# A change to a kernel

A Trainium2 kernel in raw Bass. Each change is traced through the code before it is run; then its result is given, and at the end why.

## The inputs

From the reference program:

~~~python
kernel_name = 'mk_sandwich_d1_jaxref_r8_9686e9'
~~~

The reference program's inputs, by name, type and shape:

~~~text
L0_attn_x: float32 [16, 512, 128]
L0_attn_norm_w: float32 [128]
L0_attn_norm_b: float32 [128]
L0_attn_in_proj_w: float32 [128, 512]
L0_attn_conv_w: float32 [256, 4]
L0_attn_conv_b: float32 [256]
L0_attn_x_proj_w: float32 [256, 160]
L0_attn_dt_proj_w: float32 [128, 256]
L0_attn_dt_proj_b: float32 [256]
L0_attn_A_log: float32 [256, 16]
L0_attn_D_param: float32 [256]
L0_attn_out_proj_w: float32 [256, 128]
L0_ffn_router_weight: float32 [16, 128]
L0_ffn_router_bias: float32 [16]
L0_ffn_gate_proj_bias: float32 [16, 256]
L0_ffn_up_proj_bias: float32 [16, 256]
L0_ffn_down_proj_bias: float32 [16, 128]
L0_ffn_gate_proj_blocks: uint8 [16, 256, 64]
L0_ffn_gate_proj_scales: uint8 [16, 256, 4]
L0_ffn_up_proj_blocks: uint8 [16, 256, 64]
L0_ffn_up_proj_scales: uint8 [16, 256, 4]
L0_ffn_down_proj_blocks: uint8 [16, 128, 128]
L0_ffn_down_proj_scales: uint8 [16, 128, 8]
~~~

## The kernel

This version passes the check below. Parts that the changes do not touch are left out, as marked.

~~~python
# ... lines 1 to 3 stand in the diff
F32, BF16, I32, U32, U8 = (mybir.dt.float32, mybir.dt.bfloat16, mybir.dt.int32,
                           mybir.dt.uint32, mybir.dt.uint8)
F8 = mybir.dt.float8e4
ALU = mybir.AluOpType
ACT = mybir.ActivationFunctionType
AX = mybir.AxisListType
P = 128
NB, L, DM = 16, 512, 128
DI, NS, TAPS = 256, 16, 4
HALF = DI // P
JT = L // P
TOKENS = NB * L
NE, FI, TOPK = 16, 256, 4
FH = FI // P
EPS = 1e-5
GATE_MAX, SIG_SCALE = 7.0, 1.702
TILE = 256
REGION = TOKENS + TILE
NT = TOKENS * TOPK // TILE + NE
ROW = 3 * DM + 4
ID, WEIGHT = 3 * DM // 2, 3 * DM // 2 + 1
NO_TOKEN = 1 << 20
CHUNKS, CW = 12, 1024
def build(nc, x, norm_w, norm_b, in_w, conv_w, conv_b, xp_w, dt_w, dt_b, a_log, d_par, out_w,
          rt_w, rt_b, g_bias, u_bias, d_bias, g_blk, g_scl, u_blk, u_scl, d_blk, d_scl, out):
    rows_d = nc.dram_tensor("expert_rows", ((NE + 1) * REGION, ROW // 2), U32).ap()
    yk_d = nc.dram_tensor("expert_out", (TOKENS * TOPK, DM), F32).ap()
    x1_d = nc.dram_tensor("x_mid", (NB, L, DM), F32).ap()
    with ExitStack() as ctx:
        def sb(name, shape, dt=F32):
            return ctx.enter_context(nc.sbuf_tensor(name, shape, dt))
        keep = dict(
            ident=sb("ident", [P, P]), identb=sb("identb", [P, P], BF16),
            w_all=sb("w_all", [P, CHUNKS * CW], BF16),
            bg=sb("bg", [P, NE * FH]), bu=sb("bu", [P, NE * FH]),
            wx=sb("wx", [P, 2 * DI]), wc=sb("wc", [P, TAPS, DI]),
            xpw=sb("xpw", [P, HALF, P + 2 * NS]), xpw3=sb("xpw3", [P, HALF, 3, 2 * NS]),
            dtw=sb("dtw", [P, DI]), ow=sb("ow", [P, HALF, DM]), a_neg=sb("a_neg", [P, HALF, NS]),
            nw=sb("nw", [P, 1]), nbias=sb("nbias", [P, 1]), cb=sb("cb", [P, HALF]),
            dtb=sb("dtb", [P, HALF]), dpar=sb("dpar", [P, HALF]), rtw=sb("rtw", [P, NE]),
            rtb=sb("rtb", [P, NE]), sel=sb("sel", [96, 2 * NS, P], BF16),
            tri=sb("tri", [P, P], BF16), onesb=sb("onesb", [P, P], BF16),
            eps_col=sb("eps_col", [P, 1]), one_col=sb("one_col", [P, 1]), dg=sb("dg", [P, HALF, P]),
            tab_e=sb("tab_e", [1, NT], I32), tab_r=sb("tab_r", [1, NT], I32),
            hs_wd=sb("hs_wd", [P, 4 * HALF * L]),
            cs_bd=sb("cs_bd", [P, 4 * L]),
            base=sb("base", [P, NE]), ebase=sb("ebase", [P, NE]), iota_e=sb("iota_e", [P, NE]),
        )
        setup_phase(nc, keep, g_blk, g_scl, u_blk, u_scl, d_blk, d_scl, g_bias, u_bias, norm_w,
                    norm_b, in_w, conv_w, conv_b, xp_w, dt_w, dt_b, a_log, d_par, out_w, rt_w,
# ... lines 54 to 57 left out
def setup_phase(nc, keep, g_blk, g_scl, u_blk, u_scl, d_blk, d_scl, g_bias, u_bias, norm_w,
                norm_b, in_w, conv_w, conv_b, xp_w, dt_w, dt_b, a_log, d_par, out_w, rt_w, rt_b):
    ident, identb, w_all = keep["ident"], keep["identb"], keep["w_all"]
    with ExitStack() as ctx:
        def sb(name, shape, dt=F32):
            return ctx.enter_context(nc.sbuf_tensor(name, shape, dt))
        def sem(name):
            return ctx.enter_context(nc.semaphore(name))
# ... lines 66 to 75 left out
        loaded, loaded_g, loaded_u, loaded_d, made, link, quant, turned, stored = (
            sem(n) for n in ("loaded", "loaded_g", "loaded_u", "loaded_d", "made", "link",
                             "quant", "turned", "stored"))
        w_in, a_exp, sel_made = sem("w_in"), sem("a_exp"), sem("sel_made")
# ... lines 80 to 83 left out
        def _(sp):
            for m, (blk, scl, done) in enumerate(((g_blk, g_scl, loaded_g),
                                                  (u_blk, u_scl, loaded_u))):
                for h in range(FH):
                    dst = codes_w[:, m * CB:(m + 1) * CB].rearrange(
                        "p (e h c) -> p e h c", e=NE, h=FH)[:, :, h, :]
                    sp.dma_start(dst, blk[:, h * P:(h + 1) * P, :].rearrange("e p c -> p e c")
                                 ).then_inc(done, 16)
                    dst = scl_w[:, m * 32:(m + 1) * 32].rearrange(
                        "p (e h c) -> p e h c", e=NE, h=FH)[:, :, h, :]
                    sp.dma_start(dst, scl[:, h * P:(h + 1) * P, :].rearrange("e p c -> p e c"),
                                 allow_slow_non_contiguous=True).then_inc(done, 16)
# ... lines 96 to 99 left out
            for dst, src in ((keep["bg"], g_bias), (keep["bu"], u_bias)):
                for h in range(FH):
                    sp.dma_start(dst[:].rearrange("p (e h) -> p e h", h=FH)[:, :, h:h + 1],
# ... lines 103 to 122 left out
        def _(pool):
# ... lines 124 to 133 left out
            nc.gpsimd.tensor_scalar(keep["ebase"][:], keep["iota_e"][:], float(REGION), None,
                                    ALU.mult).then_inc(made, 1)
# ... lines 136 to 143 left out
            for part in range(3):
                pool.wait_ge(sel_made, 2 + part)
                nc.gpsimd.affine_select(out=sel[:], in_=sel[:], compare_op=ALU.not_equal,
                                        fill=1.0, base=-32 * part, pattern=[[-1, 2 * NS], [0, P]],
                                        channel_multiplier=1).then_inc(sel_made, 1)
            nc.gpsimd.affine_select(out=tri[:], in_=tri[:], compare_op=ALU.is_ge, fill=1.0,
                                    base=0, pattern=[[-1, P]], channel_multiplier=1)
        @block.vector
        def _(dve):
            words = [loaded_g, loaded_u, loaded_d]
            W = 4 * CB // 4
            steps = 0
            def step(ins):
                ins.then_inc(link, 1)
            for m in range(3):
                dve.wait_ge(words[m], 16 * LOADS[m])
                w = codes_w[:, m * W:(m + 1) * W]
                lo, hi = (t[:].bitcast(U32)[:, m * W:(m + 1) * W] for t in (lo8, hi8))
                if m:
                    dve.wait_ge(link, steps)
                tmp = [part[:, i, 0:W] for i in range(4)]
                step(nc.vector.tensor_scalar(tmp[0], w, 0x07070707, 2, ALU.bitwise_and,
                                             ALU.logical_shift_left))
                step(nc.vector.tensor_scalar(tmp[1], w, 0x08080808, 4, ALU.bitwise_and,
                                             ALU.logical_shift_left))
                step(nc.vector.tensor_scalar(tmp[2], w, 2, 0x1c1c1c1c, ALU.logical_shift_right,
                                             ALU.bitwise_and))
                step(nc.vector.tensor_scalar(tmp[3], w, 0x80808080, None, ALU.bitwise_and))
                sc = scl32[:, m * 128:(m + 1) * 128]
                step(nc.vector.tensor_copy(sc, scl8[:, m * 128:(m + 1) * 128]))
                dve.wait_ge(link, steps + 4)
                step(nc.vector.tensor_tensor(lo, tmp[0], tmp[1], ALU.bitwise_or))
                step(nc.vector.tensor_tensor(hi, tmp[2], tmp[3], ALU.bitwise_or))
                dve.wait_ge(link, steps + 5)
                step(nc.vector.tensor_scalar(sc, sc, 23, None, ALU.logical_shift_left))
                steps += 8
                dve.wait_ge(link, steps)
                for c in range(4 * m, 4 * m + 4):
                    u = c % 2
                    if c >= 2:
                        dve.wait_ge(turned, c - 1)
                    pair = wq[:, u, :].rearrange("p (b k t) -> p b k t", k=16, t=2)
                    scale = scl32[:, c * 32:(c + 1) * 32].bitcast(F32).rearrange(
                        "p (b o) -> p b o", o=1).to_broadcast([P, 32, 16])
                    for t, src in enumerate((lo8, hi8)):
                        last = nc.vector.tensor_tensor(
                            pair[:, :, :, t],
                            src[:, c * CB:(c + 1) * CB].bitcast(F8).rearrange(
                                "p (b k) -> p b k", k=16), scale, ALU.mult)
# ... lines 193 to 198 stand in the diff
                                        ALU.mult)
            for h in range(HALF):
                nc.vector.tensor_copy(
                    keep["xpw3"][:, h],
                    keep["xpw"][:, h:h + 1, P:].to_broadcast([P, 3, 2 * NS]))
            dve.wait_ge(made, 3)
            for h in range(HALF):
                nc.vector.tensor_scalar(keep["dg"][:, h], ident[:], keep["dpar"][:, h:h + 1],
                                        None, ALU.mult)
            dve.wait_ge(a_exp, 1)
            nc.vector.tensor_scalar(keep["a_neg"][:], keep["a_neg"][:], -1.0, None, ALU.mult)
        @block.tensor
        def _(pe):
            pe.wait_ge(made, 3)
            for c in range(CHUNKS):
                u = c % 2
                pe.wait_ge(quant, c + 1)
                if c >= 2:
                    pe.wait_ge(stored, c - 1)
                for t in range(CW // P):
                    last = nc.tensor.transpose(wps[u][:, t * P:(t + 1) * P],
                                               wq[:, u, t * P:(t + 1) * P], identb[:])
                last.then_inc(turned, 1)
        @block.scalar
        def _(act):
            for c in range(CHUNKS):
                act.wait_ge(turned, c + 1)
                nc.scalar.activation(w_all[:, c * CW:(c + 1) * CW], wps[c % 2][:], ACT.Copy,
                                     scale=64.0).then_inc(stored, 1)
            act.wait_ge(w_in, NW * 16)
            nc.scalar.activation(keep["a_neg"][:], keep["a_neg"][:], ACT.Exp).then_inc(a_exp, 1)
def mamba_phase(nc, keep, x, d_bias, rows_d, x1_d):
    ident, identb = keep["ident"], keep["identb"]
    base, iota_e = keep["base"], keep["iota_e"]
    RING = 4
    AHEAD = 2
    LAG = 3
    with ExitStack() as ctx:
        def sb(name, shape, dt=F32):
            return ctx.enter_context(nc.sbuf_tensor(name, shape, dt))
        def bank(name):
            return ctx.enter_context(nc.psum_tensor(name, [P, 512], F32))
        def sem(name):
            return ctx.enter_context(nc.semaphore(name))
        wx, wc, xpw, xpw3, dtw, ow, a_neg, nw, nbias, cb, dtb, dg, rtw, rtb = (
            keep[n] for n in ("wx", "wc", "xpw", "xpw3", "dtw", "ow", "a_neg", "nw", "nbias",
                              "cb", "dtb", "dg", "rtw", "rtb"))
        sel, tri, onesb, eps_col, one_col = (keep[n] for n in ("sel", "tri", "onesb", "eps_col",
                                                               "one_col"))
# ... lines 248 to 257 left out
        xa = sb("xa", [P, JT, DM])
# ... lines 259 to 263 left out
        hn = sb("hn", [P, JT, DM])
# ... lines 265 to 272 left out
        dA = sb("dA", [P, RING, HALF * L])
        dBu = sb("dBu", [P, 2, HALF * L])
        cs = keep["cs_bd"][:].rearrange("p (r l) -> p r l", r=RING)
        hs = keep["hs_wd"][:].rearrange("p (r l) -> p r l", r=RING)
        hc = sb("hc", [P, RING, HALF * L])
        xb = sb("xb", [P, JT, DM])
        y2 = sb("y2", [P, HALF * L])
        o = sb("o", [P, JT, DM])
# ... lines 281 to 285 left out
        x1s = sb("x1s", [P, JT, DM])
        xn = sb("xn", [P, JT, DM])
        xnT = sb("xnT", [P, L])
        rest = sb("rest", [P, JT, DM])
# ... lines 290 to 305 left out
        spans = dict(cmp=NT * NE, ti=NT, ef=NT, valid=NT, rowf=NT, cnt=NE, cnti=NE, ntile=NE,
# ... lines 307 to 316 left out
        bdf, bdr = hc_free[0:96, 0:NE * DM], hc_free[0:96, NE * DM:2 * NE * DM]
        bdm = az[:].bitcast(BF16)[0:96, :]
        bds = keep["cs_bd"][:].bitcast(BF16)[0:96, 0:NE * DM]
# ... lines 320 to 331 left out
        S = {n: sem(n) for n in names}
# ... lines 333 to 343 left out
        def early(b, k):
            return isinstance(b, int) and b < k
# ... lines 346 to 352 left out
        def _(sp):
            def load_x(b, dst, done):
                sp.dma_start(dst[:], x[bass.ds(b, 1)].rearrange("a (j p) c -> p (a j) c", p=P)
                             ).then_inc(S[done], 16)
            def store_x1(b):
                sp.wait_ge(S["x1_ready"], b + 1)
                sp.dma_start(x1_d[bass.ds(b, 1)].rearrange("a (j p) c -> p (a j) c", p=P), x1s[:]
# ... lines 360 to 374 left out
            sp.dma_start(bdf, d_bias.rearrange("(o e) h -> o (e h)", o=1).to_broadcast(
                [96, NE * DM])).then_inc(S["bd_in"], 16)
            sp.wait_ge(S["pad_made"], 2)
            sp.wait_ge(S["end_ready"], 1)
            with sp.Fori(0, NE) as e:
                end = sp.value_load(endi[0:1, bass.ds(e, 1)], min_val=0,
                                    max_val=NE * REGION - TILE)
                sp.dma_start(rows_d[bass.ds(end, TILE), :].rearrange("(p s) c -> p s c", s=2),
                             pad.bitcast(U32)).then_inc(S["padded"], 16)
            sp.dma_start(rows_d[NE * REGION:NE * REGION + TILE, :].rearrange(
# ... lines 385 to 388 left out
        def _(act):
            def exp_ln_tables():
                nc.scalar.preload_act_table_set("natural_log_exp_and_others")
            def pre_r1(b, p):
                act.wait_ge(S["var_ready"], b + 1)
                nc.scalar.activation(lnv[:], mv[:, p, :, 1], ACT.Ln, bias=eps_col[:]
                                     ).then_inc(S["rs_act"], 1)
                act.wait_ge(S["rs_act"], 2 * b + 1)
                nc.scalar.activation(r1[:, p], lnv[:], ACT.Exp, scale=-0.5
                                     ).then_inc(S["r1_ready"], 1)
            def pre_r2(b, p):
                act.wait_ge(S["q_ready"], b + 1)
                nc.scalar.activation(lnv[:], qv[:], ACT.Ln, bias=eps_col[:]
                                     ).then_inc(S["rs_act"], 1)
                act.wait_ge(S["rs_act"], 2 * b + 2)
                nc.scalar.activation(r2[:], lnv[:], ACT.Exp, scale=-0.5
                                     ).then_inc(S["r2_ready"], 1)
            def normal(dst, src, r, mr, done):
                for j in range(JT):
                    last = nc.scalar.activation(dst[:, j, :], src[:, j, :], ACT.Identity,
                                                scale=r[:, j:j + 1], bias=mr[:, j:j + 1])
                last.then_inc(done, 1)
# ... lines 411 to 420 left out
            def pre_hT(b, p):
                act.wait_ge(S["hT_ps"], b + 1)
                nc.scalar.activation(hT[:, TAPS - 1:], pP[:], ACT.Identity, scale=nw[:],
                                     bias=nbias[:]).then_inc(S["hT_ready"], 1)
            def pre_xs(b, p, h):
# ... lines 426 to 428 left out
                nc.scalar.activation(lin[:, 0, h], pP[:], ACT.Identity,
                                     bias=cb[:, h:h + 1]).then_inc(S["xs_ready"], 1)
            def pre_res(b, p, h):
                act.wait_ge(S["res_ps"], 2 * b + h + 1)
                nc.scalar.activation(lin[:, 1, h], pP[:], ACT.Copy
                                     ).then_inc(S["sres_ready"], 1)
            def pre_silu(b, p):
# ... lines 436 to 439 left out
                nc.scalar.activation(xsr[:, p], lin[:], ACT.Silu).then_inc(S["silu_ready"], 1)
                exp_ln_tables()
            def pre_dr(b, p):
                act.wait_ge(S["dr_ps"], b + 1)
                nc.scalar.activation(dr[:], pP[:], ACT.Copy).then_inc(S["dr_ready"], 1)
            def pre_z(b, p, h):
# ... lines 446 to 448 left out
                nc.scalar.activation(zt[:, h * L:(h + 1) * L], pP[:], ACT.Identity,
                                     bias=dtb[:, h:h + 1]).then_inc(S["z_ready"], 1)
            def pre_bc(b, p):
# ... lines 452 to 454 left out
                nc.scalar.activation(bcf[:], pP[0:96, :], ACT.Copy)
                nc.scalar.activation(bcs[:, p], pP[0:96, :], ACT.Copy
# ... lines 457 to 460 left out
            def pre_softplus_exp(b, p):
                act.wait_ge(S["pre_act"], 2 * b + 1)
                nc.scalar.activation(az[:], az[:], ACT.Exp, scale=-1.0
                                     ).then_inc(S["pre_act"], 1)
            def pre_softplus_ln(b, p):
                act.wait_ge(S["pre_act"], 2 * b + 2)
                nc.scalar.activation(az[:], az[:], ACT.Ln, bias=one_col[:]
                                     ).then_inc(S["ln_ready"], 1)
            def decay(b, p, n):
# ... lines 470 to 472 left out
                if not early(g, RING):
                    act.wait_ge(S["h_done"], g - RING + 1)
                buf = dA[:, n % RING]
                nc.scalar.activation(buf[:, 0:L], delta[:, p, 0:L], ACT.Exp,
                                     scale=a_neg[:, 0, n:n + 1])
                nc.scalar.activation(buf[:, L + 1:], delta[:, p, L + 1:], ACT.Exp,
                                     scale=a_neg[:, 1, n:n + 1]).then_inc(S["da_ready"], 1)
            def copy_c(b, p, n):
                g = b * NS + n
                act.wait_ge(S["c_ps"], g + 1)
                if not early(g, RING):
                    act.wait_ge(S["hc_ready"], g - RING + 1)
                nc.scalar.activation(cs[:, n % RING], pC[n % 2][:], ACT.Copy
                                     ).then_inc(S["cs_ready"], 1)
            def post_rstd(b, ready, v, l, r, done, k):
                act.wait_ge(ready, b + 1)
                nc.scalar.activation(l[:], v[:, :, 1], ACT.Ln, bias=eps_col[:]
                                     ).then_inc(S["post_act"], 1)
                act.wait_ge(S["post_act"], POST_ACT * b + k)
                nc.scalar.activation(r[:], l[:], ACT.Exp, scale=-0.5).then_inc(done, 1)
            def post_xnT(b, p):
                act.wait_ge(S["xnT_ps"], b + 1)
                nc.scalar.activation(xnT[:], pQ[:], ACT.Copy).then_inc(S["xnT_ready"], 1)
            def post_hi(b, p):
# ... lines 497 to 499 left out
                nc.scalar.activation(rows[:, p, :, 0:DM], xn[:], ACT.Copy
                                     ).then_inc(S["rhi_ready"], 1)
            def post_rank(b):
# ... lines 503 to 505 left out
                nc.scalar.activation(rk[:], pQ[:, 0:(JT + 1) * NE], ACT.Copy
                                     ).then_inc(S["rk_done"], 1)
            def post_mid(b, p):
                act.wait_ge(S["rr_ready"], b + 1)
                nc.scalar.activation(rows[:, p, :, DM:2 * DM], rest[:], ACT.Copy
# ... lines 511 to 588 left out
            nc.scalar.activation(keep["hs_wd"][:], keep["w_all"][:, 8 * CW:], ACT.Copy)
            act.wait_ge(S["bd_in"], 16)
            nc.scalar.activation(bds, bdf, ACT.Copy).then_inc(S["bdh_ready"], 1)
        @block.gpsimd
        def _(pool):
            def scaled_state(b, n):
# ... lines 595 to 597 left out
                if not early(g, RING):
                    pool.wait_ge(S["hc_used"], g - RING + 1)
                nc.gpsimd.tensor_tensor(
                    hc[:, n % RING].rearrange("p (h l) -> p h l", h=HALF),
                    hs[:, n % RING].rearrange("p (h l) -> p h l", h=HALF),
                    cs[:, n % RING].rearrange("p (o l) -> p o l", o=1).to_broadcast([P, HALF, L]),
                    ALU.mult).then_inc(S["hc_ready"], 1)
            def scatter(b, p, k, j):
                words = rows[:].bitcast(U32)[:, p]
                if j == 0:
                    if k == 0:
                        pool.wait_ge(S["rows_ready"], b + 1)
                        pool.wait_ge(S["slots_ready"], b + 1)
                        pool.sem_inc(S["passed"], 1)
                        nc.gpsimd.tensor_copy(words[:, :, ID], idb[:]).then_inc(S["meta"], 1)
                    else:
                        pool.wait_ge(S["sc_done"], b * 256 + 64 * k)
                        pool.sem_inc(S["passed"], 1)
                        nc.gpsimd.tensor_scalar(words[:, :, ID], words[:, :, ID], 1, None,
                                                ALU.add).then_inc(S["meta"], 1)
                    nc.gpsimd.tensor_copy(words[:, :, WEIGHT].bitcast(F32), wts[:, p, :, k]
                                          ).then_inc(S["meta"], 1)
                    pool.wait_ge(S["meta"], b * META + 2 * k + 2)
                    pool.sem_inc(S["passed"], 1)
                    if k == TOPK - 1:
                        nc.gpsimd.tensor_scalar(idb[:], idb[:], TOPK * L, None, ALU.add
                                                ).then_inc(S["meta"], 1)
                c = j * TOPK + k
                nc.gpsimd.indirect_dma_start(
                    rows_d, bass.IndirectOffsetOnAxis(ap=slu[:, p, c:c + 1], axis=0),
# ... lines 628 to 646 left out
            nc.gpsimd.iota(T["ti"], [[1, NT]], base=0, channel_multiplier=0,
# ... lines 648 to 654 left out
        def _(dve):
            def stats(src, sts, chain, at):
# ... lines 657 to 659 left out
                dve.sem_inc(S["passed"], 1)
            def aggregate(m, sts, done):
                for j in range(JT):
                    last = nc.vector.bn_aggr(m[:, j, :], sts[:, j, :])
                last.then_inc(done, 1)
            def normal(dst, src, m, r, last_sem):
                for j in range(JT):
                    last = nc.vector.tensor_scalar(dst[:, j, :], src[:, j, :], m[:, j, 0:1],
                                                   r[:, j:j + 1], ALU.subtract, ALU.mult)
# ... lines 669 to 675 left out
            def pre_q(b, p):
                dve.wait_ge(S["r1_ready"], b + 1)
                nc.vector.tensor_tensor(qv[:], mv[:, p, :, 1], r1[:, p], ALU.mult
                                        ).then_inc(S["pre"], 1)
                dve.wait_ge(S["pre"], b * PRE + 5)
                nc.vector.tensor_tensor(qv[:], qv[:], r1[:, p], ALU.mult
                                        ).then_inc(S["q_ready"], 1)
            def pre_norm(b, p):
# ... lines 684 to 686 left out
                nc.vector.tensor_tensor(r12[:], r1[:, p], r2[:], ALU.mult
                                        ).then_inc(S["pre"], 1)
                dve.wait_ge(S["pre"], b * PRE + 6)
                nc.vector.scalar_tensor_tensor(m12[:], mv[:, p, :, 0], -1.0, r12[:], ALU.mult,
                                               ALU.mult).then_inc(S["m12_ready"], 1)
# ... lines 692 to 701 left out
            def pre_delta(b, p):
                dve.wait_ge(S["ln_ready"], b + 1)
                nc.vector.scalar_tensor_tensor(delta[:, p], zt[:], 0.0, az[:], ALU.max, ALU.add
                                               ).then_inc(S["delta_ready"], 1)
                dve.wait_ge(S["delta_ready"], b + 1)
                nc.vector.tensor_tensor(du[:, p].rearrange("p h l -> p (h l)"), delta[:, p],
                                        xs[:, p].rearrange("p h l -> p (h l)"), ALU.mult
                                        ).then_inc(S["du_ready"], 1)
            def drive(b, p, n):
# ... lines 711 to 716 left out
                nc.vector.tensor_tensor(
                    dBu[:, n % 2].rearrange("p (h l) -> p h l", h=HALF), du[:, p],
                    pB[n % 2][:].rearrange("p (o l) -> p o l", o=1).to_broadcast([P, HALF, L]),
                    ALU.mult).then_inc(S["dbu_ready"], 1)
            def scan(b, n):
# ... lines 722 to 724 left out
                if not early(g, RING):
                    dve.wait_ge(S["hc_ready"], g - RING + 1)
                nc.vector.tensor_tensor_scan(hs[:, n % RING], dA[:, n % RING], dBu[:, n % 2],
                                             0.0, ALU.mult, ALU.add).then_inc(S["h_done"], 1)
# ... lines 729 to 733 left out
            def post_y(b, p):
# ... lines 735 to 737 left out
                nc.vector.tensor_tensor(y2[:], sres[:, p].rearrange("p h l -> p (h l)"), pY[:],
                                        ALU.mult).then_inc(S["y3_ready"], 1)
            def post_o(b):
                dve.wait_ge(S["skip_ready"], b + 1)
                dve.wait_ge(S["op_ps"], b + 1)
                nc.vector.tensor_tensor(o[:].rearrange("p j c -> p (j c)"),
                                        o[:].rearrange("p j c -> p (j c)"), pQ[:], ALU.add
# ... lines 745 to 748 left out
            def post_x1(b):
# ... lines 750 to 755 left out
                nc.vector.tensor_tensor(x1s[:], o[:], xb[:], ALU.add
# ... lines 757 to 760 left out
            def post_xn(b):
                dve.wait_ge(S["xr_ready"], b + 1)
                nc.vector.scalar_tensor_tensor(m3[:], mv3[:, :, 0], -1.0, rr3[:], ALU.mult,
                                               ALU.mult).then_inc(S["m3_ready"], 1)
            def post_rest(b, p):
                dve.wait_ge(S["rhi_ready"], b + 1)
                nc.vector.tensor_tensor(rest[:], xn[:], rows[:, p, :, 0:DM], ALU.subtract
                                        ).then_inc(S["rr_ready"], 1)
            def post_lo(b, p):
                dve.wait_ge(S["rmid_ready"], b + 1)
                nc.vector.tensor_tensor(rows[:, p, :, 2 * DM:3 * DM], rest[:],
                                        rows[:, p, :, DM:2 * DM], ALU.subtract
                                        ).then_inc(S["rows_ready"], 1)
            def post_top(b):
                dve.wait_ge(S["lg_ps"], b + 1)
                nc.vector.tensor_tensor(
                    lg[:], pQ[:, 0:JT * NE].rearrange("p (j e) -> p j e", e=NE),
                    rtb[:].rearrange("p (o e) -> p o e", o=1).to_broadcast([P, JT, NE]),
                    ALU.add).then_inc(S["lg_done"], 1)
                dve.wait_ge(S["lg_done"], b + 1)
                dve.sem_inc(S["passed"], 1)
# ... lines 782 to 785 left out
                dve.sem_inc(S["passed"], 1)
# ... lines 787 to 802 left out
                with nc.allow_low_precision(reason="sums of at most one 1: exact in bf16"):
                    for j in range(JT):
                        last = nc.vector.tensor_reduce(picked[:, j],
                                                       hot[:, j].rearrange("p k e -> p e k"),
                                                       AX.X, ALU.add)
                last.then_inc(S["m_ready"], 1)
            def post_slots(b, p):
                dve.wait_ge(S["ex_ready"], b + 1)
                nc.vector.tensor_reduce(sm[:], ex[:], AX.X, ALU.add).then_inc(S["post"], 1)
# ... lines 812 to 816 left out
                nc.vector.tensor_tensor(
                    wts[:, p], ex[:],
                    rc[:].rearrange("p (j o) -> p j o", o=1).to_broadcast([P, JT, TOPK]),
                    ALU.mult)
                dve.wait_ge(S["rk_done"], b + 1)
                nc.vector.tensor_tensor(
                    pos[:], rk[:, 0:JT * NE].rearrange("p (j e) -> p j e", e=NE),
                    base[:].rearrange("p (o e) -> p o e", o=1).to_broadcast([P, JT, NE]),
                    ALU.add).then_inc(S["post"], 1)
                dve.wait_ge(S["post"], b * POST + 16)
                nc.vector.tensor_tensor(base[:], base[:], rk[:, JT * NE:], ALU.add)
                for j in range(JT):
                    last = nc.vector.tensor_tensor(
                        hp[:, j], hot[:, j],
                        pos[:, j:j + 1].to_broadcast([P, TOPK, NE]), ALU.mult)
                last.then_inc(S["post"], 1)
                dve.wait_ge(S["post"], b * POST + 17)
                nc.vector.tensor_reduce(slf[:], hp[:].rearrange("p j k e -> p (j k) e"), AX.X,
                                        ALU.add).then_inc(S["post"], 1)
# ... lines 836 to 899 left out
            chain(nc.vector.tensor_scalar(cnti, T["cnt"], float(TILE - 1), None, ALU.add))
            chain(nc.vector.tensor_scalar(cnti, cnti, 8, None, ALU.logical_shift_right))
            chain(nc.vector.tensor_copy(T["ntile"], cnti))
            chain(nc.vector.tensor_tensor_scan(T["cum"], T["ones_e"], T["ntile"], 0.0, ALU.mult,
                                               ALU.add))
            chain(nc.vector.tensor_tensor(T["first"], T["cum"], T["ntile"], ALU.subtract))
            chain(nc.vector.scalar_tensor_tensor(T["first"], T["first"], -float(TILE),
                                                 keep["ebase"][0:1, :], ALU.mult, ALU.add))
            wide = [1, NT, NE]
# ... lines 909 to 912 left out
            chain(nc.vector.tensor_reduce(T["ef"], cmp, AX.X, ALU.add))
# ... lines 914 to 918 left out
            chain(nc.vector.tensor_tensor(
                cmp, cmp, T["first"].rearrange("p (o e) -> p o e", o=1).to_broadcast(wide),
                ALU.mult))
            chain(nc.vector.tensor_reduce(T["rowf"], cmp, AX.X, ALU.add))
            chain(nc.vector.tensor_scalar(T["ti"], T["ti"], float(TILE), -float(NE * REGION),
                                          ALU.mult, ALU.add))
            chain(nc.vector.tensor_tensor(T["ti"], T["ti"], T["valid"], ALU.mult))
            chain(nc.vector.scalar_tensor_tensor(T["rowf"], T["rowf"], float(NE * REGION), T["ti"],
                                                 ALU.add, ALU.add))
            chain(nc.vector.tensor_scalar(keep["tab_e"][:], T["ef"], float(NE - 1), None, ALU.min))
# ... lines 929 to 937 left out
        def _(pe):
# ... lines 939 to 998 left out
            def gather_state(b, n, h):
# ... lines 1000 to 1004 left out
                last = mm(pY[:, h * L:(h + 1) * L], ident[:], hc[:, n % RING, h * L:(h + 1) * L],
# ... lines 1006 to 1010 left out
            def post_out(b):
# ... lines 1012 to 1014 left out
                for j in range(JT):
                    for h in range(HALF):
                        last = mm(pQ[:, j * DM:(j + 1) * DM],
# ... lines 1018 to 1073 left out
                elif post and slot == 14:
                    post_rank(b - 1)
            def batch(b, p):
                pre, post = not late(b, 1), not early(b, 1)
                for n in range(NS):
                    second = following(b, p, n, 2)
                    if second:
                        spread_b(*second)
                    if n >= LAG:
                        first_of(b, p, n, pre, post)
                    before = (b, n - LAG) if n >= LAG else (b - 1, NS + n - LAG)
                    if n >= LAG or post:
                        gather_state(*before, 0)
                    if second:
                        spread_c(*second)
                    if n in (13, 14):
                        add_direct(p, n - 13)
                    if n >= LAG or post:
                        gather_state(*before, 1)
                    if n < LAG:
                        first_of(b, p, n, pre, post)
                    second_of(b, p, n, pre, post)
            pe.wait_ge(S["w_pool"], 3)
            for slot in range(NS):
                first_of(-1, 1, slot, True, False)
                second_of(-1, 1, slot, True, False)
            spread_b(0, 0, 0)
            spread_b(0, 0, 1)
            spread_c(0, 0, 0)
            spread_c(0, 0, 1)
            schedule(pe, batch)
            for n in range(NS - LAG, NS):
                for h in range(HALF):
                    gather_state(NB - 1, n, h)
            for slot in range(NS):
                first_of(NB, 0, slot, False, True)
                second_of(NB, 0, slot, False, True)
def expert_phase(nc, keep, rows_d, yk_d):
    identb, w_all, wd32 = keep["identb"], keep["w_all"], keep["hs_wd"]
    bds = keep["cs_bd"][:].bitcast(BF16)[0:96, 0:NE * DM]
    tab_e, tab_r = keep["tab_e"], keep["tab_r"]
    RING = 8
    LEAD, LAG = 2, 2
    with ExitStack() as ctx:
        def sb(name, shape, dt=F32):
            return ctx.enter_context(nc.sbuf_tensor(name, shape, dt))
        def bank(name, dt=F32):
            return ctx.enter_context(nc.psum_tensor(name, [P, 2048 // (4 if dt == F32 else 2)],
                                                    dt))
        def sem(name):
# ... lines 1124 to 1130 stand in the diff
        yo = sb("yo", [P, 4, 2, DM])
        pick = sb("pick", [96, P], BF16)
        pX = [bank(f"pX{i}", BF16) for i in range(2)]
        pG = [bank(f"pG{i}") for i in range(2)]
        pU = [bank(f"pU{i}") for i in range(2)]
# ... lines 1136 to 1144 stand in the diff
        def schedule(eng, tile):
            for t in range(RING):
                tile(t, t)
            with eng.Fori(1, NT // RING - 1) as i:
                for u in range(RING):
                    tile(i * RING + u, u)
            for t in range(NT - RING, NT):
                tile(t, t % RING)
        def early(t, k):
            return isinstance(t, int) and t < k
        def late(t, k):
            return isinstance(t, int) and t >= NT - k
        def scattered(t, u):
            if isinstance(t, int):
                return 32 * (t // 4 + 1)
            return (t - u) * 8 + (u // 4) * 32 + 32
        @block.sync
        def _(sp):
            def tile(t, u):
                row = sp.value_load(tab_r[0:1, bass.ds(t, 1)], min_val=0, max_val=NE * REGION)
                if not early(t, RING):
                    sp.wait_ge(y_out[u % 4], scattered(t - RING, u))
                sp.dma_start(xr[:].bitcast(U32)[:, u], rows_d[bass.ds(row, TILE), :].rearrange(
                    "(p s) c -> p s c", s=2)).then_inc(rows_in[u], 16)
            schedule(sp, tile)
        @block.gpsimd
        def _(pool):
            nc.gpsimd.memset(pick[:], 0.0).then_inc(pick_made, 1)
            for part in range(3):
                pool.wait_ge(pick_made, part + 1)
                nc.gpsimd.affine_select(out=pick[:], in_=pick[:], compare_op=ALU.not_equal,
# ... lines 1176 to 1185 stand in the diff
                        yo[:, u % 4, sx, :], None, bounds_check=TOKENS * TOPK - 1,
                        oob_is_err=False).then_inc(y_out[u % 4], 16)
            schedule(pool, tile)
            for q in range(4):
                pool.wait_ge(y_out[q], 8 * NT)
        @block.scalar
        def _(act):
            def evac_x(t, u):
                act.wait_ge(xT_ps, t + 1)
                if not early(t, 4):
                    act.wait_ge(u_ps, t - 3)
                nc.scalar.activation(xT[:, u % 4], pX[u % 2][:, 0:3 * TILE], ACT.Copy
                                     ).then_inc(xT_ready, 1)
            def evac_y(t, u):
                act.wait_ge(o_ps, t + 1)
# ... lines 1201 to 1220 stand in the diff
                evac_x(t, t)
            schedule(act, tile)
            for t in range(NT - LAG, NT):
# ... lines 1224 to 1244 stand in the diff
                        ut[:, q, h * TILE:(h + 1) * TILE], pU[q][:, h * TILE:(h + 1) * TILE],
                        keep["bu"][:, bass.ds(e * FH + h, 1)], GATE_MAX + 1.0, ALU.add, ALU.min)
# ... lines 1247 to 1268 stand in the diff
            def turn(t, u):
                turns = 16 * (t // RING + 1) if isinstance(t, int) else (t - u) * (
                    16 // RING) + 16
                pe.wait_ge(rows_in[u], turns)
                if not early(t, 2):
                    pe.wait_ge(xT_ready, t - 1)
                for part in range(3):
                    for sx in range(2):
                        at = (part * 2 + sx) * P
                        last = nc.tensor.transpose(pX[u % 2][:, at:at + P],
                                                   xr[:, u, sx, part * DM:(part + 1) * DM],
                                                   identb[:])
                last.then_inc(xT_ps, 1)
            def expert_of(t):
                return pe.value_load(tab_e[0:1, bass.ds(t, 1)], min_val=0, max_val=NE - 1)
            held = {}
# ... lines 1285 to 1291 stand in the diff
                    for h in range(FH):
                        for part in range(3):
                            last = mm(ps[q][:, h * TILE:(h + 1) * TILE],
                                      w_all[:, bass.ds(m * 4 * CW + (e * FH + h) * P, P)],
                                      xT[:, u % 4, part * TILE:(part + 1) * TILE],
                                      start=(part == 0), stop=(part == 2))
                    last.then_inc(done, 1)
# ... lines 1299 to 1305 stand in the diff
                    mm(dst, pick[:], bds[:, bass.ds(e * DM, DM)], start=True, stop=False)
                    for h in range(FH):
                        last = mm(dst, it[:, q, h * TILE + sx * P:h * TILE + (sx + 1) * P],
                                  wd32[:, bass.ds((e * FH + h) * DM, DM)], start=False,
                                  stop=(h == FH - 1))
                last.then_inc(o_ps, 1)
            def tile(t, u):
                held[u] = expert_of(t)
                if u < LAG and not early(t, LAG):
                    held[u - LAG] = expert_of(t - LAG)
                gate_up(t, u, held[u])
                if not early(t, LAG):
                    down(t - LAG, u % 2, held[u - LAG])
                if not late(t, LEAD):
                    turn(t + LEAD, (u + LEAD) % RING)
            for t in range(LEAD):
                turn(t, t)
            pe.wait_ge(pick_made, 4)
            schedule(pe, tile)
            for t in range(NT - LAG, NT):
                down(t, t % 2, expert_of(t))
def combine_phase(nc, keep, yk_d, x1_d, out):
    with ExitStack() as ctx:
        def sb(name, shape, dt=F32):
            return ctx.enter_context(nc.sbuf_tensor(name, shape, dt))
        def sem(name):
            return ctx.enter_context(nc.semaphore(name))
        SETS = 4
        yk = sb("yk", [P, SETS, JT, TOPK, DM])
        xm = sb("xm", [P, SETS, JT, DM])
        pair = sb("pair", [P, 2, JT, 2, DM])
        mo = sb("mo", [P, 2, JT, DM])
        res = sb("res", [P, 2, JT, DM])
        st = sb("stc", [P, 2, JT, 6])
        mv = sb("mvc", [P, 2, JT, 2])
        lnv, rr = sb("lnvc", [P, 2, JT]), sb("rrc", [P, 2, JT])
        eps = sb("epsc", [P, 1])
        yk_in = [sem(f"yk_in{q}") for q in range(SETS)]
        xm_in = [sem(f"xm_in{q}") for q in range(SETS)]
        stored = [sem(f"cstored{q}") for q in range(2)]
        eps_made, pair_ready, mo_ready, st_ready, v_ready, l_ready, r_ready, n_ready = (
            sem(n) for n in ("eps_made", "pair_ready", "mo_ready", "st_ready", "cv_ready",
                             "cl_ready", "cr_ready", "cn_ready"))
        res_ready, passed2 = sem("res_ready"), sem("passed2")
        block = ctx.enter_context(nc.Block())
        def schedule(eng, step):
            for c in range(SETS):
                step(c, c)
            with eng.Fori(1, NB // SETS) as i:
                for u in range(SETS):
                    step(i * SETS + u, u)
        def early(c, k):
            return isinstance(c, int) and c < k
# ... lines 1359 to 1362 left out
        def _(sp):
            def step(c, u):
                if not early(c, SETS):
                    sp.wait_ge(pair_ready, c - SETS + 1)
                sp.dma_start(yk[:, u].rearrange("p j k c -> p j (k c)"),
                             yk_d[bass.ds(c * L * TOPK, L * TOPK), :].rearrange(
# ... lines 1369 to 1371 left out
                sp.dma_start(xm[:, u], x1_d[bass.ds(c, 1)].rearrange(
# ... lines 1373 to 1375 left out
        def _(pool):
            nc.gpsimd.memset(eps[:], EPS).then_inc(eps_made, 1)
            def step(c, u):
# ... lines 1379 to 1381 left out
                pool.sem_inc(passed2, 1)
                nc.gpsimd.tensor_tensor(pair[:, u % 2], yk[:, u, :, 0:2], yk[:, u, :, 2:4],
                                        ALU.add).then_inc(pair_ready, 1)
            schedule(pool, step)
        @block.scalar
        def _(act):
            def step(c, u):
                q = u % 2
                act.wait_ge(v_ready, c + 1)
                nc.scalar.activation(lnv[:, q], mv[:, q, :, 1], ACT.Ln, bias=eps[:]
                                     ).then_inc(l_ready, 1)
                act.wait_ge(l_ready, c + 1)
                nc.scalar.activation(rr[:, q], lnv[:, q], ACT.Exp, scale=-0.5
                                     ).then_inc(r_ready, 1)
                act.wait_ge(res_ready, c + 1)
                act.dma_start(out[bass.ds(c, 1)].rearrange("a (j p) c -> p (a j) c", p=P),
# ... lines 1398 to 1404 left out
        def _(dve):
            def total(c, u):
# ... lines 1407 to 1410 left out
                nc.vector.tensor_tensor(mo[:, q], pair[:, q, :, 0], pair[:, q, :, 1], ALU.add
# ... lines 1412 to 1417 left out
                dve.sem_inc(passed2, 1)
# ... lines 1419 to 1421 left out
            def finish(c, u):
                q = u % 2
                dve.wait_ge(r_ready, c + 1)
                for j in range(JT):
                    last = nc.vector.tensor_scalar(mo[:, q, j], mo[:, q, j], mv[:, q, j, 0:1],
                                                   rr[:, q, j:j + 1], ALU.subtract, ALU.mult)
# ... lines 1428 to 1432 left out
                nc.vector.tensor_tensor(res[:, q], mo[:, q], xm[:, u], ALU.add
# ... lines 1434 to 1447 left out
_OUTS = [((NB, L, DM), 'float32')]
def kernel(**inputs):
    import numpy as _np
    import concourse.bacc as _bacc
    from concourse import mybir as _mybir
    from concourse.bass_utils import run_bass_kernel_spmd as _run
# ... lines 1454 to 1462 left out
    for i, (shape, dtype) in enumerate(_OUTS):
# ... lines 1464 to 1468 left out
~~~

## The check

Each version is built for the chip and then run in the instruction-level simulator with its race detector on. The run must end, and the outputs must be finite and agree with the reference within bounds. A version can fail by a data race, a semaphore race, a deadlock, NaN or inf, wrong values, a read of memory that it has not written, or a refusal by the build. The simulator fills memory that was never written with NaN and refuses most reads of bytes that still belong to an earlier tile.

## Change 1, to the kernel above

~~~diff
--- before.py
+++ after.py
@@ -1,3 +1,4 @@
+import math
 from contextlib import ExitStack
 import concourse.bass as bass
 from concourse import mybir
@@ -193,6 +194,7 @@
                     last.then_inc(quant, 1)
             dve.wait_ge(loaded, 16 * 4)
             nc.vector.tensor_scalar(keep["bu"][:], keep["bu"][:], 1.0, None, ALU.add)
+            nc.vector.tensor_scalar(keep["bg"][:], keep["bg"][:], SIG_SCALE, None, ALU.mult)
             dve.wait_ge(w_in, NW * 16)
             for k in range(TAPS):
                 nc.vector.tensor_tensor(keep["wc"][:, k], keep["wx"][:, 0:DI], cw[:, :, k],
@@ -1124,7 +1126,6 @@
             return ctx.enter_context(nc.semaphore(name))
         xr = sb("xr", [P, RING, 2, ROW], BF16)
         xT = sb("xT", [P, 4, 3 * TILE], BF16)
-        gt = sb("gt", [P, 2, FH * TILE])
         sg = sb("sg", [P, 2, FH * TILE])
         ut = sb("ut", [P, 2, FH * TILE])
         it = sb("it", [P, 2, FH * TILE])
@@ -1136,9 +1137,9 @@
         pO = [bank(f"pO{i}") for i in range(2)]
         pick_made, xT_ps, xT_ready, g_ps, u_ps = (
             sem(n) for n in ("pick_made", "xT_ps", "xT_ready", "g_ps", "u_ps"))
-        g_ready, u_ready, sg_ready, glu_ready, it_ready, o_ps, y_ready, e_passed = (
-            sem(n) for n in ("g_ready", "u_ready", "sg_ready", "glu_ready", "it_ready", "o_ps",
-                             "y_ready", "e_passed"))
+        u_ready, sg_ready, glu_ready, it_ready, o_ps, y0_ready, y1_ready, e_passed = (
+            sem(n) for n in ("u_ready", "sg_ready", "glu_ready", "it_ready", "o_ps", "y0_ready",
+                             "y1_ready", "e_passed"))
         rows_in = [sem(f"rows_in{r}") for r in range(RING)]
         y_out = [sem(f"y_out{q}") for q in range(4)]
         block = ctx.enter_context(nc.Block())
@@ -1176,10 +1177,10 @@
                                         fill=1.0, base=-32 * part, pattern=[[0, P]],
                                         channel_multiplier=1).then_inc(pick_made, 1)
             def tile(t, u):
-                pool.wait_ge(y_ready, t + 1)
-                pool.sem_inc(e_passed, 1)
                 ids = xr[:].bitcast(U32)
-                for sx in range(2):
+                for sx, y_ready in ((0, y0_ready), (1, y1_ready)):
+                    pool.wait_ge(y_ready, t + 1)
+                    pool.sem_inc(e_passed, 1)
                     nc.gpsimd.indirect_dma_start(
                         yk_d, bass.IndirectOffsetOnAxis(ap=ids[:, u, sx, ID:ID + 1],
                                                         axis=0),
@@ -1201,20 +1202,22 @@
                 if not early(t, 4):
                     act.wait_ge(y_out[u % 4], scattered(t - 4, (u - 4) % RING))
                 weight = xr[:].bitcast(F32)[:, u, :, WEIGHT]
-                for sx in range(2):
-                    last = nc.scalar.activation(yo[:, u % 4, sx],
-                                                pO[u % 2][:, sx * DM:(sx + 1) * DM],
-                                                ACT.Copy, scale=weight[:, sx:sx + 1])
-                last.then_inc(y_ready, 1)
+                nc.scalar.activation(yo[:, u % 4, 0], pO[u % 2][:, 0:DM], ACT.Copy,
+                                     scale=weight[:, 0:1]).then_inc(y0_ready, 1)
+            def glu(t, q):
+                e = act.value_load(tab_e[0:1, bass.ds(t, 1)], min_val=0, max_val=NE - 1)
+                act.wait_ge(g_ps, t + 1)
+                if not early(t, 2):
+                    act.wait_ge(it_ready, t - 1)
+                for h in range(FH):
+                    last = nc.scalar.activation(
+                        sg[:, q, h * TILE:(h + 1) * TILE], pG[q][:, h * TILE:(h + 1) * TILE],
+                        ACT.Silu, scale=SIG_SCALE, bias=keep["bg"][:, bass.ds(e * FH + h, 1)])
+                last.then_inc(sg_ready, 1)
             def tile(t, u):
-                q = u % 2
+                glu(t, u % 2)
                 if not early(t, LAG):
                     evac_y(t - LAG, (u - LAG) % RING)
-                act.wait_ge(g_ready, t + 1)
-                if not early(t, 2):
-                    act.wait_ge(glu_ready, t - 1)
-                nc.scalar.activation(sg[:, q], gt[:, q], ACT.Sigmoid, scale=SIG_SCALE
-                                     ).then_inc(sg_ready, 1)
                 if not late(t, LEAD):
                     evac_x(t + LEAD, (u + LEAD) % RING)
             for t in range(LEAD):
@@ -1224,21 +1227,12 @@
                 evac_y(t, t % RING)
         @block.vector
         def _(dve):
-            def gate(t, q):
+            glu_max = GATE_MAX * SIG_SCALE / (1.0 + math.exp(-GATE_MAX * SIG_SCALE))
+            def up(t, q):
                 e = dve.value_load(tab_e[0:1, bass.ds(t, 1)], min_val=0, max_val=NE - 1)
-                dve.wait_ge(g_ps, t + 1)
+                dve.wait_ge(u_ps, t + 1)
                 if not early(t, 2):
-                    dve.wait_ge(sg_ready, t - 1)
                     dve.wait_ge(it_ready, t - 1)
-                dve.sem_inc(e_passed, 1)
-                for h in range(FH):
-                    last = nc.vector.tensor_scalar(
-                        gt[:, q, h * TILE:(h + 1) * TILE], pG[q][:, h * TILE:(h + 1) * TILE],
-                        keep["bg"][:, bass.ds(e * FH + h, 1)], GATE_MAX, ALU.add, ALU.min)
-                last.then_inc(g_ready, 1)
-                return e
-            def up(t, q, e):
-                dve.wait_ge(u_ps, t + 1)
                 dve.sem_inc(e_passed, 1)
                 for h in range(FH):
                     last = nc.vector.tensor_scalar(
@@ -1247,22 +1241,30 @@
                 last.then_inc(u_ready, 1)
             def inner(t, q):
                 dve.wait_ge(sg_ready, t + 1)
-                nc.vector.tensor_tensor(gt[:, q], gt[:, q], sg[:, q], ALU.mult
-                                        ).then_inc(glu_ready, 1)
+                nc.vector.tensor_scalar(sg[:, q], sg[:, q], glu_max, 1.0 / SIG_SCALE, ALU.min,
+                                        ALU.mult).then_inc(glu_ready, 1)
                 dve.wait_ge(glu_ready, t + 1)
                 dve.wait_ge(u_ready, t + 1)
                 if not early(t, 2):
                     dve.wait_ge(o_ps, t - 1)
-                nc.vector.scalar_tensor_tensor(it[:, q], ut[:, q], 1.0 - GATE_MAX, gt[:, q],
+                nc.vector.scalar_tensor_tensor(it[:, q], ut[:, q], 1.0 - GATE_MAX, sg[:, q],
                                                ALU.max, ALU.mult).then_inc(it_ready, 1)
+            def evac_y(t, u):
+                dve.wait_ge(y0_ready, t + 1)
+                if not early(t, 4):
+                    dve.wait_ge(y_out[u % 4], scattered(t - 4, (u - 4) % RING))
+                dve.sem_inc(e_passed, 1)
+                weight = xr[:].bitcast(F32)[:, u, :, WEIGHT]
+                nc.vector.tensor_scalar(yo[:, u % 4, 1], pO[u % 2][:, DM:2 * DM], weight[:, 1:2],
+                                        None, ALU.mult).then_inc(y1_ready, 1)
             def tile(t, u):
-                q = u % 2
-                e = gate(t, q)
-                if not early(t, 1):
-                    inner(t - 1, 1 - q)
-                up(t, q, e)
+                up(t, u % 2)
+                inner(t, u % 2)
+                if not early(t, LAG):
+                    evac_y(t - LAG, (u - LAG) % RING)
             schedule(dve, tile)
-            inner(NT - 1, 1)
+            for t in range(NT - LAG, NT):
+                evac_y(t, t % RING)
         @block.tensor
         def _(pe):
             mm = nc.tensor.matmul
@@ -1285,7 +1287,7 @@
             def gate_up(t, u, e):
                 q = u % 2
                 pe.wait_ge(xT_ready, t + 1)
-                for m, (ps, done, left) in enumerate(((pG, g_ps, g_ready), (pU, u_ps, u_ready))):
+                for m, (ps, done, left) in enumerate(((pG, g_ps, sg_ready), (pU, u_ps, u_ready))):
                     if not early(t, 2):
                         pe.wait_ge(left, t - 1)
                     pe.sem_inc(e_passed, 1)
@@ -1299,7 +1301,8 @@
             def down(t, q, e):
                 pe.wait_ge(it_ready, t + 1)
                 if not early(t, 2):
-                    pe.wait_ge(y_ready, t - 1)
+                    pe.wait_ge(y0_ready, t - 1)
+                    pe.wait_ge(y1_ready, t - 1)
                 pe.sem_inc(e_passed, 1)
                 for sx in range(2):
                     dst = pO[q][:, sx * DM:(sx + 1) * DM]
~~~

### Trace

1. Hunks in order.
 - `import math` is added.
 - Setup, DVE: `keep["bg"]` is multiplied by `SIG_SCALE` in place.
 - Expert phase: buffer `gt` is dropped, 2·512·4 = 4 KiB per partition freed.
 - Semaphores: `g_ready`, `y_ready` go; `y0_ready`, `y1_ready` come; eight names before and after.
 - Pool: one scatter per half, each behind its own semaphore.
 - ACT: `evac_y` writes only half 0 of `yo`; new `glu` reads PSUM `pG[q]` and `bg`, writes `sg`; tile order is glu, evac_y, evac_x.
 - DVE: `gate` goes; `up` loads its own `e`; `inner` clamps `sg` in place and is no longer one tile late; new `evac_y` writes half 1 from `pO`.
 - PE: `pG` reuse waits on `sg_ready`; `pO` reuse waits on both y semaphores.

2. Is the arithmetic the same? Before: z = min(g + b, 7), product z·sigmoid(1.702 z). Now ACT computes silu(1.702·g + 1.702·b) = 1.702·z'·sigmoid(1.702 z') with z' unclamped. DVE then does `glu_max, 1.0 / SIG_SCALE, ALU.min, ALU.mult`. With x = 11.914, `glu_max` = x/(1+e^-x) = silu(x). Silu rises for positive x and lies below that cap for every smaller input, its negative dip included, so clamping after equals clamping before. Dividing by 1.702 restores z·sigmoid. The old code had no lower clamp on the gate. The identity holds.

3. Is `bg` loaded before it is scaled, and scaled once? `for dst, src in ((keep["bg"], g_bias), (keep["bu"], u_bias))` with two h gives four DMAs; `dve.wait_ge(loaded, 16 * 4)` fits exactly those four. The increment of that DMA is in a left-out line, but 16·4 matches only if both tensors count. The multiply stands once, outside any loop, beside the `bu` add on disjoint bytes. The printed code reads `bg` only in the expert phase's `glu`, after the setup block. Scale is an immediate and bias a [P,1] pointer, the form that the Trainium skill's ScalarE page gives for an ACTIVATE; PSUM input and fp32 SBUF output are legal.

4. Are other uses of removed names left? `gt` occurred in `gate`, in the sigmoid and in `inner`, all replaced. `g_ready` occurred in the ACT tile, `gate` and `gate_up`, all replaced. `y_ready` in the Pool tile is now a loop variable over the two new semaphores. No dangling name shows.

5. `sg` slot reuse. ACT `glu(t)` writes `sg[q]` after `act.wait_ge(it_ready, t - 1)`. For t = 2 that is 1: tile 0's `scalar_tensor_tensor`, the last reader of `sg[0]`, has completed. For t = 143 it is 142, tile 141. DVE's in-place clamp waits `sg_ready, t + 1`, and its own consumer waits `glu_ready, t + 1`, so the same-engine read after write is fenced by a semaphore, which the Trainium skill's VectorE page requires. Both h halves run in ACT order and the increment sits on the second.

6. `pG` bank reuse. `gate_up(2)` waits `sg_ready` ≥ 1, set by the last of tile 0's two activations, now the only readers of `pG[0]`. ACT reads after `g_ps` ≥ t+1, counted on the last matmul into that bank. While ACT reads `pG[q]` PE can only be in the other gate bank or in separate `pU`, `pO`, `pX` tensors. No collision here.

7. `ut` and `it`. `up(t)` waits `u_ps, t + 1` and `it_ready, t - 1`, so tile t−2's read of `ut[q]` is done. `inner` waits `u_ready, t + 1` before reading it. `it[q]` is written after `o_ps, t - 1`, which is `down(t-2)` finished. Dropping the old `sg_ready` wait in `gate` only protected `gt`, which no longer exists.

8. `pO` is one bank read by ACT (columns 0–127) and DVE (128–255). Could both read at once? The Trainium skill's PSUM page calls even read against read on one bank and quadrant a collision. DVE's `dve.wait_ge(y0_ready, t + 1)` holds it until ACT's read of tile t has completed, because the increment sits on that activation. ACT's next read is tile t+1, in the other bank; tile t+2 needs `o_ps` of t+2, and `down(t+2)` waits `y0_ready` and `y1_ready` ≥ t+1. So the bank has one owner at a time. DVE has no `o_ps` wait of its own, but ACT waited `o_ps, t + 1` before the activation that raises `y0_ready`, so the order carries over.

9. `yo` and `y_out`. DVE writes `yo[:, u%4, 1]` after `y_out[u % 4]` reaches `scattered(t - 4, ...)`. Numbers: t = 8, u = 0 symbolic gives scattered(4, 4) = 0·8 + 32 + 32 = 64, two tiles times two DMAs of 16. Correct. t = 6, u = 6: (2−2)·8 + 0 + 32 = 32. Correct.
 A new possibility: tile t's half-0 scatter may start, and raise `y_out[q]`, while DVE is still at this wait. Can those increments stand in for tile t−4's? They start only after `y0_ready` t+1, and ACT raised that after its own wait for the same full value. So all of t−4's increments have landed before any of t's begin, and before DVE reaches its wait. The value is already met and later increments merely push it higher. SP's wait for t−8 on the same semaphore can likewise overlap t−4's increments, so this shape is not new.

10. Pool order: `pool.wait_ge(y0)`, scatter 0, `wait_ge(y1)`, scatter 1. Each source half is complete at issue. Two scatters of one tile share `y_out[q]`, but every wait asks for a multiple of 32, all data of both. The last Pool wait, 8·NT = 1152 per slot, matches 36 tiles × 32.

11. `xr` reuse: DVE now reads the weight from `xr` slot u. SP refills the slot for t+8 after `y_out` for tile t, and scatter 1 of t follows `y1_ready`, raised by that very DVE instruction. ACT's read precedes scatter 0. Ordered. The two DVE inputs are a PSUM tensor and an SBUF [P,1] scalar, at most one PSUM tensor.

12. Deadlock? PE turns 0 and 1; ACT prelude evac_x 0, 1. PE tile 0: gate_up(0), turn(2); tile 1: gate_up(1), turn(3). ACT tile 0: glu(0), evac_x(2). DVE tile 0: up, inner. PE tile 2: gate_up(2) needs xT_ready 3, sg 1, u 1, all there; down(0) needs it_ready 1; turn(4). ACT tile 2: glu(2), evac_y(0) after o_ps 1, evac_x(4). DVE tile 2: inner(2) needs o_ps 1, then evac_y(0) needs y0 1. PE tile 4: gate_up needs xT_ready 5 from ACT tile 2; down(2) needs y0, y1 ≥ 1, from ACT and DVE tile 2. In general PE tile t leans on ACT and DVE tiles t−2, and they on PE tile t. No cycle.
 Tail: PE down(142), down(143) need it_ready 143 and 144 and y's of tiles 140 and 141, raised in tiles 142 and 143. ACT and DVE then drain 142 and 143 in equal order. It ends.

13. ACT's `value_load` of `tab_e` uses the same form as DVE and PE; the table comes from the earlier phase. Silu already runs in `pre_silu`, and Copy sits in every table set per the Trainium skill's ScalarE page. Builder limits on ACT registers are not shown.

14. Weighing: no fault was found. The riskiest new access is DVE's read of `pO` beside ACT's; `dve.wait_ge(y0_ready, t + 1)` closes it, with PE's double wait closing the rewrite. Residual doubt is DVE's redundant `y_out` wait and the register-indexed bias on ACT. The forecast is a pass.

Verdict before the run: it passes the check (chance of passing: 88 in 100).

### Result

The version passed the check. It also gave the right result on a Trainium2 chip.

## Why change 1 passed

A near version failed with a data race:

~~~text
PsumBankConflict: PSUM bank conflict (core 0): DVE READ(pO0) and the earlier Activation READ(pO0) both use PSUM bank 6, partitions 0-31, and nothing orders them: the earlier instruction is Activation instruction #1354 and engine DVE is only synchronized with Activation instructions through #1353.
Prior Instruction I-6268 : ACT Activation wait:S[o_ps]>=1 out=[dt.float32@yo_set:[[1024, 128], [1, 128]]] in=[dt.float32@pO0_set:[[512, 128], [1, 128]], 0, dt.float32@xr_set+193:[[3104, 128], [194, 1]], 0] func=ActivationFunctionType.Copy  update:S[y0_ready]++1
[cut]
~~~

From that version to this one:

~~~diff
--- before.py
+++ after.py
@@ -1251,5 +1251,5 @@
                                                ALU.max, ALU.mult).then_inc(it_ready, 1)
             def evac_y(t, u):
-                dve.wait_ge(o_ps, t + 1)
+                dve.wait_ge(y0_ready, t + 1)
                 if not early(t, 4):
                     dve.wait_ge(y_out[u % 4], scattered(t - 4, (u - 4) % RING))
~~~

The riskiest place is `pO[u % 2]`. After the change ACT reads `pO[u % 2][:, 0:DM]` and DVE reads `pO[u % 2][:, DM:2 * DM]`: different columns of one PSUM bank, both filled by the same `down`.

The Trainium skill's PSUM page decides the case. Two engines must not touch one bank and quadrant at once, two reads included, whatever the columns. The message applies the same rule to the two reads.

In this version `dve.wait_ge(y0_ready, t + 1)` delays DVE until ACT's read of tile t has completed, since that activation carries `.then_inc(y0_ready, 1)`. PE's return to the bank is closed by `pe.wait_ge(y0_ready, t - 1)` and `pe.wait_ge(y1_ready, t - 1)` in `down`.

The near version waited on `o_ps` there instead, which PE raises for both readers alike. Its message names the pair: DVE READ(pO0) against ACT I-6268, which waits `S[o_ps]>=1` and updates `S[y0_ready]++1`, both in bank 6. DVE was synchronized only through Activation #1353, one short of #1354. The differing wait supplies exactly that missing edge.

Before the change ACT alone read `pO`, both halves in turn, so no second reader existed.

The trace in hindsight. Step 8 decided it: it asked whether both engines could read the bank together and closed it with the `y0_ready` wait, the line that the near version lacks.

One statement there is false: "DVE has no `o_ps` wait of its own". `inner(t)` has `dve.wait_ge(o_ps, t - 1)`, as step 12 itself uses; `evac_y` has none. The conclusion stands, because `y0_ready` carries the order anyway.

The recounts hold: `scattered(4, 4)` is 64, NT is 144, and 8·144 = 36·32 = 1152.

Step 3 rested partly on the left-out DMA increment, and step 14 left the register-indexed bias on ACT open. The pass settles that the build accepts that bias and that the extra `y_out` wait in `evac_y` raises no semaphore race in the checker. The chip run separately gave the right result.

To carry over. When the evacuation of one PSUM bank is split between ACT and DVE and both read the same quadrant, check that one engine's read waits on the other's completion and not only on the matmul's semaphore, even if their columns are disjoint and both only read.
